# A change to a kernel

A Trainium2 kernel in Tile for eight cores. Each change is traced through the code before it is run; then its result is given, and at the end why.

## The inputs

From the reference program:

~~~python
kernel_name = 'mk_flamingo_gated_d1_seqx_r4_ec1fc5'
~~~

The reference program's inputs, by name, type and shape, before any split over the cores:

~~~text
x: bfloat16 [32, 256, 256]
ctx_1024: bfloat16 [32, 77, 256]
g_xattn: bfloat16 [1]
g_ffn: bfloat16 [1]
L0_xattn_ln_g: bfloat16 [256]
L0_xattn_ln_b: bfloat16 [256]
L0_xattn_w_in: bfloat16 [1024, 256]
L0_xattn_wp_w1: bfloat16 [128, 256]
L0_xattn_wp_b1: bfloat16 [128]
L0_xattn_wp_ln_g: bfloat16 [128]
L0_xattn_wp_ln_b: bfloat16 [128]
L0_xattn_wp_w2: bfloat16 [3, 128]
L0_xattn_wp_b2: bfloat16 [3]
L0_xattn_w_out: bfloat16 [256, 1024]
L0_xattn_b_out: bfloat16 [256]
L0_ffn_Wq: bfloat16 [256, 256]
L0_ffn_Wk: bfloat16 [256, 256]
L0_ffn_Wv: bfloat16 [256, 256]
L0_ffn_Wo: bfloat16 [256, 256]
L0_ffn_Wff: bfloat16 [256, 256]
~~~

## The kernel

This version passes the check below. Parts that the changes do not touch are left out, as marked.

~~~python
import contextlib
import numpy as np
import concourse.bass as bass
from concourse import mybir
from concourse.libnrt import (
    PhysicalAddress,
    get_dma_mask_from_physical,
    logical_to_physical_core_id,
)
BF = mybir.dt.bfloat16
F32 = mybir.dt.float32
I32 = mybir.dt.int32
ALU = mybir.AluOpType
ACT = mybir.ActivationFunctionType
AX = mybir.AxisListType
NB = 4
M = 77
H = 8
NTOK = 8192.0
NCTX = 32.0 * 77.0
CH = ("core_a", "core_b", "hbm")
def input_shard_spec():
    return {
        "x": (CH, None, None),
        "ctx_1024": (CH, None, None),
    }
# ... lines 27 to 55 left out
        engines = [e for e in range(16) if mask >> e & 1][:8]
# ... lines 57 to 64 left out
def kernel(tc, ins, outs):
    nc = tc.nc
    V, S, G, T = nc.vector, nc.scalar, nc.gpsimd, nc.tensor
# ... lines 68 to 70 left out
    with contextlib.ExitStack() as es:
# ... lines 72 to 74 left out
        psB = es.enter_context(tc.psum_pool(name="psB", bufs=4))
        dr = es.enter_context(tc.tile_pool(name="dr", bufs=1, space=bass.MemoryType.DRAM))
        def big():
            return psA.tile([128, 1024], F32, name="big")
        def mm():
            return psB.tile([128, 512], F32, name="mm")
        def st():
            return mm()
        def q4(name, shape, dt=BF):
            return wk.tile(shape, dt, name=name, tag="q4", bufs=14)
        gat = cp.tile([128, NB, 8, 512], BF, name="gat")
        g8 = cp.tile([128, 8, 2, 260], BF, name="g8")
# ... lines 87 to 94 left out
        xs = cp.tile([128, NB, 2, 256], BF, name="xs")
        ctab = cp.tile([128, 400], F32, name="ctabs")
        gb = cp.tile([128, 2, 256], BF, name="gb")
        cx = cp.tile([M, NB, 256], BF, name="cx")
# ... lines 99 to 104 left out
        win = q4("win", [128, H, 256])
# ... lines 106 to 108 left out
        gg = cp.tile([128, 2], BF, name="gg")
        G.dma_start(out=gg[:, 0:1], in_=ins["g_xattn"][:].partition_broadcast(128))
        G.dma_start(out=gg[:, 1:2], in_=ins["g_ffn"][:].partition_broadcast(128))
        w1 = cp.tile([128, 256], BF, name="w1")
        nc.sync.dma_start(out=w1[:], in_=ins["L0_xattn_wp_w1"][:, :])
        wqkv = cp.tile([128, 3, 2, 256], BF, name="wqkv")
        for i, n in enumerate(("Wq", "Wk", "Wv")):
            nc.sync.dma_start(out=wqkv[:, i], in_=ins["L0_ffn_" + n].rearrange("(k p) c -> p k c", k=2))
        wof = cp.tile([128, 2, 512], BF, name="wof")
        nc.sync.dma_start(out=wof[:, :, 0:256], in_=ins["L0_ffn_Wo"].rearrange("(k p) c -> p k c", k=2))
        wff = cp.tile([128, 2, 256], BF, name="wff")
        nc.sync.dma_start(out=wff[:], in_=ins["L0_ffn_Wff"].rearrange("(k p) c -> p k c", k=2))
        wpr = cp.tile([8, 3, 128], BF, name="wpr")
        for i, n in enumerate(("wp_b1", "wp_ln_g", "wp_ln_b")):
            nc.sync.dma_start(out=wpr[:, i], in_=ins["L0_xattn_" + n][:].partition_broadcast(8))
        w2 = cp.tile([8, 3, 128], BF, name="w2")
        nc.sync.dma_start(out=w2[:], in_=ins["L0_xattn_wp_w2"][:, :].partition_broadcast(8))
        b2 = cp.tile([8, 3], BF, name="b2")
        nc.sync.dma_start(out=b2[:], in_=ins["L0_xattn_wp_b2"][:].partition_broadcast(8))
        bo = cp.tile([128, 256], BF, name="bo")
        nc.sync.dma_start(out=bo[:], in_=ins["L0_xattn_b_out"][:].partition_broadcast(128))
        adummy = cp.tile([1, 2], F32, name="adummy")
        V.memset(adummy[:], 0.0)
        S.activation(adummy[:, 1:2], adummy[:, 0:1], ACT.Exp)
        cpow = cp.tile([128, 2, 32], F32, name="cpow")
        V.memset(cpow[:, 0], -0.5)
        V.memset(cpow[:, 1], 0.5)
        ones_b = cp.tile([128, 1], BF, name="ones_b")
        V.memset(ones_b[:], 1.0)
        mean_b = cp.tile([128, 1], BF, name="mean_b")
        V.memset(mean_b[:], 1.0 / 128.0)
        ones8 = cp.tile([8, 128], F32, name="ones8")
        V.memset(ones8[:], 1.0)
        y = cp.tile([128, NB * 2, 258], BF, name="y")
        G.memset(y[:, :, 256:258], 1.0)
        pay = cp.tile([128, 2, 260], BF, name="pay")
        G.memset(pay[:], 0.0)
        tg = cp.tile([128, 2], F32, name="tg")
        def rsqrt(o, i, col=0):
            p, n = o.shape[0], o.shape[1]
            G.tensor_tensor(o, i, cpow[0:p, col, 0:n], op=ALU.pow)
        def newton(o, i, tmp):
            y0, a, c = tmp
            V.tensor_scalar(a.bitcast(I32), i.bitcast(I32), 1, None, op0=ALU.logical_shift_right)
            V.tensor_scalar(y0.bitcast(I32), a.bitcast(I32), -1, 0x5F3759DF, op0=ALU.mult, op1=ALU.add)
            V.scalar_tensor_tensor(a, y0, -0.5, y0, op0=ALU.mult, op1=ALU.mult)
            V.tensor_tensor(c, a, i, op=ALU.mult)
            V.scalar_tensor_tensor(y0, c, 1.5, y0, op0=ALU.add, op1=ALU.mult)
            V.scalar_tensor_tensor(a, y0, -0.5, y0, op0=ALU.mult, op1=ALU.mult)
            V.tensor_tensor(c, a, i, op=ALU.mult)
            V.scalar_tensor_tensor(o, c, 1.5, y0, op0=ALU.add, op1=ALU.mult)
        def ln_stats(xin, ntile, rows, double, tagn):
            mv = wk.tile([128, 4, 2], F32, name="mv", tag=tagn + "mv")
            bs = wk.tile([128, 4, 6], F32, name="bs", tag=tagn + "bs")
            for t in range(ntile):
                V.bn_stats(bs[0:rows, t], xin[:, t, :])
            for t in range(ntile):
                V.bn_aggr(mv[0:rows, t], bs[0:rows, t])
            rs = wk.tile([128, 5, 4], F32, name="rs", tag=tagn + "rs")
            vv = rs[0:rows, 1, 0:ntile]
            if double:
                V.tensor_scalar(vv, mv[0:rows, 0:ntile, 1], 1.0 + 1e-5, 1e-10, op0=ALU.mult, op1=ALU.add)
            else:
                V.tensor_scalar(vv, mv[0:rows, 0:ntile, 1], 1e-5, None, op0=ALU.add)
            newton(rs[0:rows, 0, 0:ntile], vv, [rs[0:rows, k, 0:ntile] for k in (2, 3, 4)])
            return mv, rs[:, 0]
        def ln_apply(o, xin, ntile, rows, mv, rs):
            for t in range(ntile):
                V.tensor_scalar(o[:, t, :], xin[:, t, :], mv[0:rows, t, 0:1], rs[0:rows, t : t + 1], op0=ALU.subtract, op1=ALU.mult)
        def ln_apply_act(o, xin, ntile, rows, mv, rs, tagn):
            nb = wk.tile([128, 4], F32, name="nb", tag=tagn + "nb")
            V.scalar_tensor_tensor(nb[0:rows, 0:ntile], mv[0:rows, 0:ntile, 0], -1.0, rs[0:rows, 0:ntile], op0=ALU.mult, op1=ALU.mult)
            for t in range(ntile):
                S.activation(o[:, t, :], xin[:, t, :], ACT.Identity, scale=rs[0:rows, t : t + 1], bias=nb[0:rows, t : t + 1])
        fill = cp.tile([128, 512], BF, name="fill")
        V.memset(fill[:], 0.0)
        def warm(p, n):
            for _ in range(n):
                T.matmul(p[:, 0:512], fill[:, 0:128], fill[:], start=True, stop=True)
        def keep(n, pool=mm):
            warm(pool(), n)
        cb = cp.tile([128, 384], BF, name="cb")
        G.tensor_copy(cb[:], ctab[:, 0:384])
        ident = cb[:, 0:128]
        tmat = cb[:, 0:256]
        offd = cb[:, 256:384]
        e77, ones_f = (ctab[:, c : c + 1] for c in (387, 388))
        qmask, qone, kmask = ([ctab[:, c + e : c + e + 1] for e in range(2)] for c in (390, 392, 394))
        S.activation(tg[:], gg[:], ACT.Tanh)
        WT = cp.tile([128, 2, H, 2, 128], BF, name="WT")
        wT, wcT = WT[:, :, :, 0], WT[:, :, :, 1]
        wbar = cp.tile([128, 2, H], BF, name="wbar")
        def w_in_part(k, q, on_act):
            for c in range(2):
                h0 = 4 * q + 2 * c
                p = mm()
                for i in range(2):
                    T.matmul(p[:, i * 256 : i * 256 + 256], win[:, h0 + i, k * 128 : k * 128 + 128], tmat, start=True, stop=True)
                o = WT[:, k, h0 : h0 + 2].rearrange("p h s c -> p (h s c)")
                if on_act:
                    S.copy(o, p[:])
                else:
                    V.tensor_copy(o, p[:])
        yh = [q4("yh", [128, 4, 256]) for g in range(2)]
        yc = cp.tile([M, NB, 256], BF, name="yc")
        ych = q4("ych", [M, NB, 256])
        cps = big()
        warm(cps, 16)
        def y_scale(g):
            yb = y[:, 4 * g : 4 * g + 4, 0:256]
            V.tensor_tensor(yh[g][:], yh[g][:], gb[:, 0:1, :].to_broadcast([128, 4, 256]), op=ALU.mult)
            V.tensor_tensor(yb, yh[g][:], gb[:, 1:2, :].to_broadcast([128, 4, 256]), op=ALU.add)
        def cov(g):
            for t in range(4 * g, 4 * g + 4):
                for mh in range(2):
                    T.matmul(cps[:, mh * 512 : mh * 512 + 257], y[:, t, mh * 128 : mh * 128 + 128], y[:, t, 0:257], start=(t == 0), stop=(t == 7))
        csq = cp.tile([M, 4, NB], F32, name="csq")
        nbc = cp.tile([M, 2, NB], F32, name="nbc")
        with tc.high_priority():
            xg = [xs[:, 2 * g : 2 * g + 2].rearrange("p b j d -> p (b j) d") for g in range(2)]
            for b in range(NB):
                scc = wk.tile([M, 256], BF, name="scc")
                S.activation(scc[:], cx[:, b], ACT.Square, accum_out=csq[:, 0, b : b + 1])
                scc = wk.tile([M, 256], BF, name="scc")
                S.activation(scc[:], cx[:, b], ACT.Copy, accum_out=csq[:, 1, b : b + 1])
            mv0 = ln_stats(xg[0], 4, 128, True, "l1")
            ln_apply(yh[0], xg[0], 4, 128, *mv0)
            mv1 = ln_stats(xg[1], 4, 128, True, "l1")
            ln_apply_act(yh[1], xg[1], 4, 128, *mv1, "l1")
            V.scalar_tensor_tensor(csq[:, 2], csq[:, 1], 1.0 / 65536.0, csq[:, 1], op0=ALU.mult, op1=ALU.mult)
            V.scalar_tensor_tensor(csq[:, 2], csq[:, 0], 1.0 / 256.0, csq[:, 2], op0=ALU.mult, op1=ALU.subtract)
            V.tensor_scalar(csq[:, 2], csq[:, 2], 0.0, 1e-5, op0=ALU.max, op1=ALU.add)
            rsqrt(nbc[:, 0], csq[:, 2])
            y_scale(0)
            cov(0)
            V.scalar_tensor_tensor(nbc[:, 1], csq[:, 1], -1.0 / 256.0, nbc[:, 0], op0=ALU.mult, op1=ALU.mult)
            for b in range(NB):
                S.activation(ych[:, b], cx[:, b], ACT.Identity, scale=nbc[:, 0, b : b + 1], bias=nbc[:, 1, b : b + 1])
            y_scale(1)
            cov(1)
            V.tensor_tensor(ych[:], ych[:], gb[0:M, 0:1, :].to_broadcast([M, NB, 256]), op=ALU.mult)
            V.tensor_tensor(yc[:], ych[:], gb[0:M, 1:2, :].to_broadcast([M, NB, 256]), op=ALU.add)
            ps = st()
            for k in range(2):
                for b in range(NB):
                    T.matmul(ps[:, k : k + 1], yc[:, b, k * 128 : k * 128 + 128], ones_b[0:M], start=(b == 0), stop=(b == NB - 1))
            S.copy(pay[:, :, 0:257], cps[:].rearrange("p (a b) -> p a b", a=2)[:, :, 0:257])
            S.copy(pay[:, :, 257], ps[:, 0:2])
            inc = cc.remote_dma_broadcast_einops(
                g8[:].rearrange("p r a b -> p r (a b)"), pay[:].rearrange("p a b -> p (a b)"), remote_sem=cc.sems[0], repeat="R p f -> S p R f"
            )
            cc.wait_inc(cc.sems[0], inc, acquire=[g8[:]])
        for k in range(2):
            for q in range(2):
                w_in_part(k, q, True)
        ps = st()
        for k in range(2):
            for h in range(H):
                T.matmul(ps[:, k * 8 + h : k * 8 + h + 1], win[:, h, k * 128 : k * 128 + 128], mean_b[:], start=True, stop=True)
        S.copy(wbar[:].rearrange("p k h -> p (k h)"), ps[:, 0:16])
        def y_transposed(b):
            yT = wk.tile([128, 2, 256], BF, name="yT", bufs=4)
            p = psB.tile([128, 2, 256], BF, name="trp2", tag="mm")
            for k in range(2):
                for j in range(2):
                    T.transpose(p[:, k, j * 128 : j * 128 + 128], y[:, 2 * b + j, k * 128 : k * 128 + 128], ident)
            V.tensor_copy(yT[:], p[:])
            return yT
        yTs = [y_transposed(0), y_transposed(1)]
        ycT = cp.tile([128, 2, NB, M], BF, name="ycT")
        ycp = psB.tile([128, 2, NB, 128], BF, name="ycp", tag="mm")
        for b in range(NB):
            for k in range(2):
                T.transpose(ycp[:, k, b, 0:M], yc[:, b, k * 128 : k * 128 + 128], ident[0:M, 0:M])
        V.tensor_copy(ycT[:], ycp[:, :, :, 0:M])
        def head_stats(ps, n, outs_inv, outs_ratio, tagn):
            sq = wk.tile([128, 128], F32, name="hsq", tag=tagn + "a", bufs=1)
            V.tensor_copy(sq[:, 0 : 2 * n], ps[:, 0 : 2 * n])
            t = wk.tile([128, 5, 64], F32, name="hst", tag=tagn + "b", bufs=1)
            t0, t1, y0, a, c = (t[:, k, 0:n] for k in range(5))
            i, mu = sq[:, 0:n], sq[:, n : 2 * n]
            V.tensor_scalar(a.bitcast(I32), i.bitcast(I32), 1, None, op0=ALU.logical_shift_right)
            V.tensor_tensor(t0, mu, mu, op=ALU.mult)
            V.tensor_scalar(y0.bitcast(I32), a.bitcast(I32), -1, 0x5F3759DF, op0=ALU.mult, op1=ALU.add)
            V.scalar_tensor_tensor(t0, t0, -128.0, i, op0=ALU.mult, op1=ALU.add)
            V.scalar_tensor_tensor(a, y0, -0.5, y0, op0=ALU.mult, op1=ALU.mult)
            V.tensor_scalar(t0, t0, 1.0 / 127.0, 0.0, op0=ALU.mult, op1=ALU.max)
            V.tensor_tensor(c, a, i, op=ALU.mult)
            V.tensor_scalar(t1, t0, 1.0, None, op0=ALU.add)
            V.scalar_tensor_tensor(y0, c, 1.5, y0, op0=ALU.add, op1=ALU.mult)
            V.reciprocal(t1, t1)
            V.scalar_tensor_tensor(a, y0, -0.5, y0, op0=ALU.mult, op1=ALU.mult)
            V.tensor_scalar(t0, t0, 1.0, 2.0, op0=ALU.min, op1=ALU.mult)
            V.tensor_tensor(c, a, i, op=ALU.mult)
            for o, lo, hi, rows in outs_inv:
                V.scalar_tensor_tensor(o, c[0:rows, lo:hi], 1.5, y0[0:rows, lo:hi], op0=ALU.add, op1=ALU.mult)
            for o, lo, hi, rows in outs_ratio:
                V.tensor_tensor(o, t0[0:rows, lo:hi], t1[0:rows, lo:hi], op=ALU.mult)
        fq, sqqs, mix, rqd = {}, {}, {}, {}
        def query(b, q, sq_on_act):
            if q == 0:
                fq[b] = q4("fq", [128, H, 256])
                sqqs[b] = q4("sqq", [128, H, 256])
            for c in range(2):
                h0 = q * 4 + c * 2
                f, s = fq[b][:, h0 : h0 + 2, :], sqqs[b][:, h0 : h0 + 2, :]
                p = mm()
                for i in range(2):
                    for k in range(2):
                        T.matmul(p[:, i * 256 : i * 256 + 256], wT[:, k, h0 + i], yTs[b][:, k], start=(k == 0), stop=(k == 1))
                S.copy(f.rearrange("p h n -> p (h n)"), p[:])
                V.tensor_tensor(s, f, f, op=ALU.mult)
        def query_norms(ps, b, n):
            c0 = (b % 2) * 16
            for j in range(2):
                for h in range(H):
                    c = c0 + h * 2 + j
                    T.matmul(ps[:, c : c + 1], sqqs[b][:, h, j * 128 : j * 128 + 128], ones_b[:], start=True, stop=True)
                for k in range(2):
                    T.matmul(ps[:, n + c0 : n + c0 + 16].rearrange("p (h j) -> p j h", j=2)[:, j], yTs[b][:, k, j * 128 : j * 128 + 128], wbar[:, k], start=(k == 0), stop=(k == 1))
        def query_rows(rr, g):
            pt = psB.tile([64, 128], BF, name="rrp", tag="mm")
            T.transpose(pt[:], rr[:], ident)
            rT = wk.tile([64, 128], BF, name="rT")
            V.tensor_copy(rT[:], pt[:])
            d = None
            if g == 1:
                d = dr.tile([64, 128], BF, name="rqd")
                nc.sync.dma_start(out=d[:, :], in_=rT[:])
            for i in range(2):
                b = 2 * g + i
                mix[b] = q4("mix", [78, H, 256])
                nc.sync.dma_start(out=mix[b][77:78].rearrange("o h (j n) -> o (h j) n", j=2), in_=rT[32 + 16 * i : 48 + 16 * i, :])
                rqd[b] = q4("rqb", [M, H, 256])
                if g == 1:
                    nc.sync.dma_start(out=rqd[b][:], in_=d[16 * i : 16 * i + 16, :].flatten().rearrange("(h n) -> h n", h=H).partition_broadcast(M))
                    continue
                for h0 in range(0, H, 2):
                    r = mm()
                    for k in range(4):
                        c = i * 16 + h0 * 2 + k
                        T.matmul(r[0:M, k * 128 : k * 128 + 128], ident[0:64, c : c + 1].to_broadcast([64, M]), rT[:], start=True, stop=True)
                    S.copy(rqd[b][:, h0 : h0 + 2].rearrange("p h n -> p (h n)"), r[0:M, :])
        fkT = cp.tile([128, H, NB, 78], BF, name="fkT")
        sqks = []
        def keys(hp):
            p = big()
            for i in range(2):
                for k in range(2):
                    T.matmul(p[:, i * 512 : i * 512 + NB * M], wT[:, k, 2 * hp + i], ycT[:, k].rearrange("p b m -> p (b m)"), start=(k == 0), stop=(k == 1))
            S.copy(
                fkT[:, 2 * hp : 2 * hp + 2, :, 0:M],
                p[:].rearrange("p (i c) -> p i c", i=2)[:, :, 0 : NB * M].rearrange("p i (b m) -> p i b m", b=NB),
            )
            if hp % 2 == 1:
                s = q4("sqk", [128, H // 2, NB, M])
                sl = fkT[:, 2 * hp - 2 : 2 * hp + 2, :, 0:M]
                V.tensor_tensor(s[:], sl, sl, op=ALU.mult)
                sqks.append(s)
        rkA = cp.tile([78, 32], F32, name="rkA")
        G.memset(rkA[:], 0.0)
        kr = cp.tile([M, 32], BF, name="kr")
        def key_norms(ps):
            for b in range(NB):
                for h in range(H):
                    c = 32 + b * 8 + h
                    T.matmul(ps[0:M, c : c + 1], sqks[h // 4][:, h % 4, b], ones_b[:], start=True, stop=True)
            for b in range(NB):
                for k in range(2):
                    T.matmul(ps[0:M, 96 + b * 8 : 104 + b * 8], ycT[:, k, b], wbar[:, k], start=(k == 0), stop=(k == 1))
        def first_stats(ps):
            rr = wk.tile([128, 64], BF, name="rr")
            head_stats(
                ps, 64, [(rr[:, 0:32], 0, 32, 128), (rkA[0:M, :], 32, 64, M)], [(rr[:, 32:64], 0, 32, 128), (kr[:], 32, 64, M)], "hs"
            )
            return rr
        def second_stats(ps):
            rr = wk.tile([128, 64], BF, name="rr")
            head_stats(ps, 32, [(rr[:, 0:32], 0, 32, 128)], [(rr[:, 32:64], 0, 32, 128)], "hs")
            return rr
        def key_sums():
            ps = st()
            for k in range(2):
                for b in range(NB):
                    T.matmul(ps[:, k * 32 + b * 8 : k * 32 + b * 8 + 8], yc[:, b, k * 128 : k * 128 + 128], kr[:, b * 8 : b * 8 + 8], start=True, stop=True)
            us = cp.tile([128, 2, NB, H], BF, name="us")
            S.copy(us[:].rearrange("p k b h -> p (k b h)"), ps[:, 0:64])
            return us
        def key_rows(us):
            ps = st()
            for h in range(H):
                for k in range(2):
                    T.matmul(ps[:, h * 4 : h * 4 + 4], wT[:, k, h], us[:, k, :, h], start=(k == 0), stop=(k == 1))
            S.copy(fkT[:, :, :, 77], ps[:, 0:32].rearrange("p (h b) -> p h b", h=H))
        woT = cp.tile([128, H, 256], BF, name="woT")
        w1T = cp.tile([128, 2, 128], BF, name="w1T")
        def w_out_part(o, q):
            p = psB.tile([128, 4, 128], BF, name="trp", tag="mm")
            for i in range(4):
                h = q * 4 + i
                T.transpose(p[:, i], wout[:, o, h * 128 : h * 128 + 128], ident)
            S.copy(woT[:, q * 4 : q * 4 + 4, o * 128 : o * 128 + 128], p[:])
        def w1_part():
            p = psB.tile([128, 4, 128], BF, name="trp", tag="mm")
            for k in range(2):
                T.transpose(p[:, k], w1[:, k * 128 : k * 128 + 128], ident)
            S.copy(w1T[:], p[:, 0:2])
        def wff_part():
            wo_T = cp.tile([128, 2, 256], BF, name="wo_T")
            p = psB.tile([128, 4, 128], BF, name="trp", tag="mm")
            for r in range(2):
                for c in range(2):
                    T.transpose(p[:, c * 2 + r], wof[:, r, c * 128 : c * 128 + 128], ident)
            S.copy(wo_T[:], p[:].rearrange("p (c r) f -> p c (r f)", c=2))
            p = mm()
            for r in range(2):
                for c in range(2):
                    T.matmul(p[:, r * 256 : r * 256 + 256], wo_T[:, c, r * 128 : r * 128 + 128], wff[:, c], start=(c == 0), stop=(c == 1))
            S.copy(wof[:, :, 256:512], p[:].rearrange("p (r f) -> p r f", r=2))
        cs = cp.tile([128, 2, 260], BF, name="cs")
        qkg = cp.tile([128, 2, H], BF, name="qkg")
        h1 = cp.tile([8, 128], F32, name="h1")
        hbs = cp.tile([8, 6], F32, name="hbs")
        hmv = cp.tile([8, 4], F32, name="hmv")
        l3 = cp.tile([8, 3, 128], F32, name="l3")
        lg = cp.tile([8, 4], F32, name="lg")
        we = cp.tile([8, 8], F32, name="we")
        aw = cp.tile([8, 2], F32, name="aw")
        dA = cp.tile([8, 2, 8], F32, name="dA")
        ab = cp.tile([78, 2, 8], F32, name="ab")
        sc = cp.tile([78, NB, 8], F32, name="sc")
        pq = cp.tile([128, H], F32, name="pq")
        ss = cp.tile([8, 2], F32, name="ss")
        dec = cp.tile([8, 1], F32, name="dec")
        def covariance_sum():
            csum = big()
            for a in range(2):
                for r in range(8):
                    T.matmul(csum[:, a * 512 : a * 512 + 260], ident, g8[:, r, a], start=(r == 0), stop=(r == 7))
            S.copy(cs[:], csum[:].rearrange("p (a b) -> p a b", a=2)[:, :, 0:260])
        def global_means():
            ps = st()
            for h in range(H):
                for k in range(2):
                    T.matmul(ps[:, 2 * h : 2 + 2 * h], wT[:, k, h], cs[:, k, 256:258], start=(k == 0), stop=(k == 1))
            V.tensor_scalar(qkg[:, 0], ps[:, 0:16].rearrange("p (h c) -> p c h", c=2)[:, 0], 1.0 / NTOK, None, op0=ALU.mult)
            V.tensor_scalar(qkg[:, 1], ps[:, 0:16].rearrange("p (h c) -> p c h", c=2)[:, 1], 1.0 / NCTX, None, op0=ALU.mult)
            ps = st()
            for k in range(2):
                T.matmul(ps[0:8, 0:128], qkg[:, k], w1T[:, k], start=(k == 0), stop=(k == 1))
            V.tensor_tensor(h1[:], ps[0:8, 0:128], wpr[:, 0], op=ALU.add)
        cw = q4("cw", [128, 2, 1024])
        fm = q4("fm", [128, 2, H, 128])
        def corr_left(mh):
            p = big()
            for c in range(2):
                for k in range(2):
                    T.matmul(p[:, c * 512 : c * 512 + 512].rearrange("p (h d) -> p h d", h=4), cs[:, k, mh * 128 : mh * 128 + 128], wcT[:, k, c * 4 : c * 4 + 4], start=(k == 0), stop=(k == 1))
            S.copy(cw[:, mh], p[:])
        def corr_right():
            p = big()
            for h in range(H):
                for k in range(2):
                    T.matmul(p[:, h * 128 : h * 128 + 128], wcT[:, k, h], cw[:, k, h * 128 : h * 128 + 128], start=(k == 0), stop=(k == 1))
            V.scalar_tensor_tensor(fm[:, 0], p[:].rearrange("p (h d) -> p h d", h=H), 1.0 / NTOK, offd.unsqueeze(1).to_broadcast([128, H, 128]), op0=ALU.mult, op1=ALU.mult)
            V.tensor_tensor(fm[:, 1], fm[:, 0], fm[:, 0], op=ALU.mult)
        def corr_norm():
            ps = st()
            for h in range(H):
                T.matmul(ps[:, h : h + 1], fm[:, 1, h], ones_b[:], start=True, stop=True)
            V.tensor_copy(pq[:], ps[:, 0:8])
            ps = st()
            T.matmul(ps[0:8, 0:1], pq[:], ones_f, start=True, stop=True)
            V.tensor_copy(ss[:, 0:1], ps[0:8, 0:1])
            rsqrt(ss[:, 1:2], ss[:, 0:1], 1)
            S.activation(dec[:], ss[:, 1:2], ACT.Exp, scale=-5.0 / 16384.0)
        def mlp_steps():
            yield V.bn_stats(hbs[:], h1[:])
            yield V.bn_aggr(hmv[:, 0:2], hbs[:])
            yield V.tensor_scalar(hmv[:, 2:3], hmv[:, 1:2], 1e-5, None, op0=ALU.add)
            rsqrt(hmv[:, 3:4], hmv[:, 2:3])
            yield
            yield V.tensor_scalar(h1[:], h1[:], hmv[:, 0:1], hmv[:, 3:4], op0=ALU.subtract, op1=ALU.mult)
            yield V.tensor_tensor(h1[:], h1[:], wpr[:, 1], op=ALU.mult)
            yield V.tensor_tensor(h1[:], h1[:], wpr[:, 2], op=ALU.add)
            yield V.scalar_tensor_tensor(l3[:], h1[:].unsqueeze(1).to_broadcast([8, 3, 128]), 0.0, w2[:], op0=ALU.max, op1=ALU.mult)
            yield V.tensor_reduce(lg[:, 0:3], l3[:], axis=AX.X, op=ALU.add)
            yield V.tensor_tensor(lg[:, 0:3], lg[:, 0:3], b2[:], op=ALU.add)
            yield V.tensor_reduce(lg[:, 3:4], lg[:, 0:3], axis=AX.X, op=ALU.max, negate=True)
            S.activation(we[:, 0:3], lg[:, 0:3], ACT.Exp, bias=lg[:, 3:4], accum_out=we[:, 3:4])
            yield
            yield V.reciprocal(we[:, 4:5], we[:, 3:4])
            yield V.tensor_tensor(we[:, 4:5], we[:, 4:5], tg[0:8, 0:1], op=ALU.mult)
        def head_scales():
            V.scalar_tensor_tensor(aw[:, 0:1], we[:, 1:2], dec[:], we[:, 0:1], op0=ALU.mult, op1=ALU.add)
            V.tensor_copy(aw[:, 1:2], we[:, 2:3])
            V.tensor_scalar(aw[:], aw[:], we[:, 4:5], None, op0=ALU.mult)
            for c in range(2):
                V.tensor_scalar(dA[:, c], ctab[0:8, 0:8], aw[:, c : c + 1], None, op0=ALU.mult)
            ps = st()
            T.matmul(ps[:, 0:16], ones8[:], dA[:].rearrange("p a b -> p (a b)"), start=True, stop=True)
            V.tensor_copy(ab[:].rearrange("p a b -> p (a b)"), ps[0:78, 0:16])
            V.tensor_tensor(sc[:], rkA[:].rearrange("p (b h) -> p b h", b=NB), ab[:, 0:1, :].to_broadcast([78, NB, 8]), op=ALU.mult)
            V.scalar_tensor_tensor(sc[:], ab[:, 1:2, :].to_broadcast([78, NB, 8]), e77[0:78], sc[:], op0=ALU.mult, op1=ALU.add)
        def similarity(b, q):
            for c in range(2):
                p = mm()
                h0 = q * 4 + c * 2
                for i in range(2):
                    T.matmul(p[0:M, i * 256 : i * 256 + 256], fkT[:, h0 + i, b, 0:M], fq[b][:, h0 + i], start=True, stop=True)
                V.tensor_tensor(mix[b][0:M, h0 : h0 + 2].rearrange("p h n -> p (h n)"), p[0:M, :], rqd[b][:, h0 : h0 + 2].rearrange("p h n -> p (h n)"), op=ALU.mult)
        vz = [cp.tile([128, 2, 16, 32], BF, name=f"vz{i}") for i in range(2)]
        G.tensor_scalar(bo[:], bo[:], tg[:, 0:1], None, op0=ALU.mult)
        for b in range(NB):
            G.tensor_tensor(xs[:, b], xs[:, b], bo[:].unsqueeze(1).to_broadcast([128, 2, 256]), op=ALU.add)
        for i in range(2):
            G.memset(vz[i][:], 0.0)
        w1_part()
        with tc.high_priority(400):
            covariance_sum()
            corr_left(0)
            corr_left(1)
            global_means()
            corr_right()
            corr_norm()
            for _ in mlp_steps():
                pass
        for hp in range(4):
            keys(hp)
        query(0, 0, False)
        query(0, 1, False)
        query(1, 0, False)
        query(1, 1, False)
        qn0 = mm()
        V.memset(qn0[:, 0:128], 0.0)
        key_norms(qn0)
        query_norms(qn0, 0, 64)
        query_norms(qn0, 1, 64)
        rr0 = first_stats(qn0)
        query_rows(rr0, 0)
        us = key_sums()
        with tc.high_priority(200):
            head_scales()
        key_rows(us)
# ... lines 553 to 559 left out
        def second_half():
            qn1 = mm()
            query_norms(qn1, 2, 32)
            query_norms(qn1, 3, 32)
            query_rows(second_stats(qn1), 1)
        x1s, xls, xlTs, qTs, kTs, vvs, vws = {}, {}, {}, {}, {}, {}, {}
        def attend_values(b, q):
            if q == 0:
                vws[b] = q4("vw", [78, H, 256])
            for c in range(2):
                p = mm()
                h0 = q * 4 + c * 2
                for i in range(2):
                    T.matmul(p[0:78, i * 256 : i * 256 + 256], fkT[:, h0 + i, b], woT[:, h0 + i], start=True, stop=True)
                for i in range(2):
                    S.activation(vws[b][:, h0 + i], p[0:78, i * 256 : i * 256 + 256], ACT.Copy, scale=sc[:, b, h0 + i : h0 + i + 1])
        pos, x1st = {}, {}
        def attend_out(b, j):
            vw = vws[b]
            if j == 0:
                pos[b] = mm()
            for h in range(H):
                T.matmul(pos[b][:, j * 256 : j * 256 + 256], mix[b][:, h, j * 128 : j * 128 + 128], vw[:, h], start=(h == 0), stop=(h == H - 1))
        def residual(b):
            x1 = cp.tile([128, 2, 256], BF, name=f"x1_{b}")
            V.tensor_tensor(x1[:], pos[b][:].rearrange("p (j d) -> p j d", j=2), xs[:, b], op=ALU.add)
            x1s[b] = x1
            xls[b] = ln_stats(x1, 2, 128, False, "l2")
        def attend_norm(b):
            xl = wk.tile([128, 2, 256], BF, name="xl")
            ln_apply(xl, x1s[b], 2, 128, *xls[b])
            xlTs[b] = xl
        def attend_transposed(b):
            xl = xlTs[b]
            xlT = wk.tile([128, 2, 256], BF, name="xlT")
            p = psB.tile([128, 2, 256], BF, name="trp2", tag="mm")
            for k in range(2):
                for j in range(2):
                    T.transpose(p[:, k, j * 128 : j * 128 + 128], xl[:, j, k * 128 : k * 128 + 128], ident)
            S.copy(xlT[:], p[:])
            xlTs[b] = xlT
        prj = {}
        def project_mm(b, i):
            xlT = xlTs[b]
            p = prj[b, i] = mm()
            for m in range(2):
                for k in range(2):
                    if i < 2:
                        T.matmul(p[:, m * 256 : m * 256 + 256], wqkv[:, i, k, m * 128 : m * 128 + 128], xlT[:, k], start=(k == 0), stop=(k == 1))
                    else:
                        T.matmul(p[:, m * 256 : m * 256 + 256], xlT[:, k, m * 128 : m * 128 + 128], wqkv[:, 2, k], start=(k == 0), stop=(k == 1))
        def project_out(b, i):
            p = prj[b, i]
            if i == 2:
                vvs[b] = cp.tile([128, 2, 256], BF, name=f"vv{b}")
                S.copy(vvs[b][:].rearrange("p j n -> p (j n)"), p[:])
                return
            dst = (qTs, kTs)[i][b] = cp.tile([128, 2, 2, 256], BF, name=f"{'qk'[i]}T{b}")
# ... lines 618 to 638 left out
        def exps(b, m, e):
            et = Es[b, m, e] = q4("E", [128, 4, 2, 256])
            for g in range(2):
                S.activation(et[:, 2 * g : 2 * g + 2].rearrange("p i k n -> p (i k n)"), scs[b, m, e, g][:], ACT.Exp)
        def fold(b, m, e):
            if e == 0:
                t1s[b, m] = wk.tile([128, 2, 8, 128], BF, name="t1")
            ev = Es[b, m, e][:].rearrange("p i k n -> p (i k) n")
            V.tensor_tensor(t1s[b, m][:, e], ev[:, :, 0:128], ev[:, :, 128:256], op=ALU.add)
        prs = {}
        rsums = cp.tile([128, NB, 2, 16], F32, name="rsums")
        good = cp.tile([128, NB], F32, name="good")
        flags = cp.tile([1, NB], I32, name="flags")
        def check(b0, b1):
            n = (b1 - b0) * 32
            rs = rsums[:, b0:b1].rearrange("p b m g -> p (b m g)")
            ok = wk.tile([128, 3 * 32], F32, name="ok")
            V.tensor_scalar(ok[:, 0:n], rs, 1e-30, None, op0=ALU.is_gt)
            V.scalar_tensor_tensor(ok[:, 0:n], rs, 1e30, ok[:, 0:n], op0=ALU.is_lt, op1=ALU.mult, accum_out=good[:, b0 : b0 + 1])
            p = mm()
            T.matmul(p[0:1, 0:1], good[:, b0 : b0 + 1], ones_f, start=True, stop=True)
            V.tensor_scalar(flags[:, b0 : b0 + 1], p[0:1, 0:1], 128.0 * n - 0.5, None, op0=ALU.is_lt)
        def guarded(b0, b1):
# ... lines 662 to 667 left out
            for b in range(b0, b1):
                with tc.If(flag != 0, preferred_fallthrough_block=False):
                    for m in range(2):
                        for e in range(2):
                            scores(b, m, e)
                            et = Es[b, m, e] = ef[e]
                            for g in range(2):
                                p = scs[b, m, e, g][:].rearrange("p (c n) -> p c n", n=256)
                                nm = wk.tile([128, 4], F32, name="nm", bufs=1)
# ... lines 677 to 691 left out
        def row_sums(b, m):
            t1 = t1s[b, m][:].rearrange("p e g n -> p (e g) n")
            pr = prs[b, m] = mm()
            for c in range(4):
                T.matmul(pr[:], ident, t1[:, :, c * 32 : c * 32 + 32], start=(c == 0), stop=(c == 3))
        def values(b, m):
# ... lines 698 to 701 left out
            rm = wk.tile([128, 2, 4, 2], F32, name="rin")
# ... lines 703 to 725 left out
        gdummy = cp.tile([1, 1], F32, name="gdummy")
        def ffn_in(b, zt=None):
            zTs[b] = zt if zt is not None else wk.tile([128, 2, 256], BF, name="zT")
            V.tensor_copy(zTs[b][:, :, :].rearrange("p m n -> p (m n)"), pzs[b][:])
        def ffn_mm(b, j):
            p = pws[b, j] = pws[b, j] if (b, j) in pws and b == 3 else mm()
            for m in range(2):
                T.matmul(p[:], zTs[b][:, m, j * 128 : j * 128 + 128], wof[:, m], start=(m == 0), stop=(m == 1))
        def ffn_norms(b, j):
            if b not in r1s:
                r1 = wk.tile([128, 4, 2], F32, name="r1", bufs=4)
                nsq = wk.tile([128, 2, 2], F32, name="nsq", bufs=4)
                r1s[b] = (r1, nsq)
                wzs[b] = wk.tile([128, 2, 256], BF, name="wz", bufs=4)
            for c in range(2):
                scr = wk.tile([128, 256], BF, name="scr")
                S.activation(scr[:], pws[b, j][:, c * 256 : c * 256 + 256], ACT.Square, accum_out=r1s[b][1][:, c, j : j + 1])
        def ffn_keep(b, j):
            V.tensor_copy(wzs[b][:, j], pws[b, j][:, 256:512])
        def ffn_scale(b):
            r1, nsq = r1s[b]
            V.tensor_scalar(r1[:, 0], nsq[:, 0], 1e-24, 1e-24, op0=ALU.max, op1=ALU.mult)
            V.scalar_tensor_tensor(r1[:, 0], r1[:, 0], 1e-37, nsq[:, 1], op0=ALU.max, op1=ALU.max)
            rsqrt(r1[:, 1], r1[:, 0])
        def table_of_gelu(src):
            S.activation(gdummy[:], src, ACT.Gelu)
        def ffn_gelu(b):
            r1, _ = r1s[b]
            x2 = x1s[b]
            for j in range(2):
                ge = wk.tile([128, 256], BF, name="ge")
                w = wzs[b][:, j] if b < 3 else pws[b, j][:, 256:512]
                S.activation(ge[:], w, ACT.Gelu, scale=r1[:, 1, j : j + 1])
                V.scalar_tensor_tensor(x2[:, j], ge[:], tg[:, 1:2], x1s[b][:, j], op0=ALU.mult, op1=ALU.add)
        def deliver(b):
            x2 = x1s[b]
            _send_to_rank0(
                tc, cc, lambda r, b=b: gat[:, b, r], x2[:].rearrange("p j d -> p (j d)"), cc.sems[1 + b], (gat[:, b], 7 * 8)
            )
            with tc.If(pid == 0):
                nc.sync.dma_start(out=out[b].rearrange("(p j) d -> p (j d)", j=2), in_=x2[:].rearrange("p j d -> p (j d)"))
                nc.sync.dma_start(
                    out=out.rearrange("(r c) (p j) d -> c p r (j d)", c=NB, j=2)[b][:, 1:8], in_=gat[:, b, 1:8]
                )
        slots = {}
        def at(t, f, *args):
            slots.setdefault(t, []).append((f, args))
        s0 = [9, 13, 17, 21]
        p0 = [0, 2, 6, 10]
# ... lines 775 to 786 left out
        at(0, similarity, 1, 1)
        at(0, lambda: yTs.append(y_transposed(2)))
        at(0, lambda: yTs.append(y_transposed(3)))
        at(0, query, 2, 0, True)
        at(1, query, 2, 1, True)
        at(2, query, 3, 0, True)
        at(2, query, 3, 1, True)
        at(2, second_half)
        for b in (2, 3):
            at(p0[b] - 3, similarity, b, 0)
# ... lines 797 to 840 left out
~~~

## The check

Each version is built for the chip and then run in the instruction-level simulator with its race detector on. The run must end, and the outputs must be finite and agree with the reference within bounds. A version can fail by a data race, a semaphore race, a deadlock, NaN or inf, wrong values, a read of memory that it has not written, or a refusal by the build. The simulator fills memory that was never written with NaN and refuses most reads of bytes that still belong to an earlier tile. Tile gives a tile its slot at its first write; tiles of one tag take their slots in the order in which the code first writes them, while other ready work may be reordered; a deadlock over slots is found when the kernel is built.

## Change 1, to the kernel above

~~~diff
--- before.py
+++ after.py
@@ -194,21 +194,19 @@
         offd = cb[:, 256:384]
         e77, ones_f = (ctab[:, c : c + 1] for c in (387, 388))
         qmask, qone, kmask = ([ctab[:, c + e : c + e + 1] for e in range(2)] for c in (390, 392, 394))
-        S.activation(tg[:], gg[:], ACT.Tanh)
         WT = cp.tile([128, 2, H, 2, 128], BF, name="WT")
         wT, wcT = WT[:, :, :, 0], WT[:, :, :, 1]
         wbar = cp.tile([128, 2, H], BF, name="wbar")
-        def w_in_part(k, q, on_act):
+        win_ps = []
+        def w_in_mm(i):
+            k, h0 = i // 4, 2 * (i % 4)
+            p = mm()
+            win_ps.append(p)
             for c in range(2):
-                h0 = 4 * q + 2 * c
-                p = mm()
-                for i in range(2):
-                    T.matmul(p[:, i * 256 : i * 256 + 256], win[:, h0 + i, k * 128 : k * 128 + 128], tmat, start=True, stop=True)
-                o = WT[:, k, h0 : h0 + 2].rearrange("p h s c -> p (h s c)")
-                if on_act:
-                    S.copy(o, p[:])
-                else:
-                    V.tensor_copy(o, p[:])
+                T.matmul(p[:, c * 256 : c * 256 + 256], win[:, h0 + c, k * 128 : k * 128 + 128], tmat, start=True, stop=True)
+        def w_in_out(i):
+            k, h0 = i // 4, 2 * (i % 4)
+            S.copy(WT[:, k, h0 : h0 + 2].rearrange("p h s c -> p (h s c)"), win_ps[i][:])
         yh = [q4("yh", [128, 4, 256]) for g in range(2)]
         yc = cp.tile([M, NB, 256], BF, name="yc")
         ych = q4("ych", [M, NB, 256])
@@ -224,30 +222,25 @@
                     T.matmul(cps[:, mh * 512 : mh * 512 + 257], y[:, t, mh * 128 : mh * 128 + 128], y[:, t, 0:257], start=(t == 0), stop=(t == 7))
         csq = cp.tile([M, 4, NB], F32, name="csq")
         nbc = cp.tile([M, 2, NB], F32, name="nbc")
-        with tc.high_priority():
-            xg = [xs[:, 2 * g : 2 * g + 2].rearrange("p b j d -> p (b j) d") for g in range(2)]
+        xgs = [xs[:, 2 * g : 2 * g + 2].rearrange("p b j d -> p (b j) d") for g in range(2)]
+        def ctx_sums():
             for b in range(NB):
                 scc = wk.tile([M, 256], BF, name="scc")
                 S.activation(scc[:], cx[:, b], ACT.Square, accum_out=csq[:, 0, b : b + 1])
                 scc = wk.tile([M, 256], BF, name="scc")
                 S.activation(scc[:], cx[:, b], ACT.Copy, accum_out=csq[:, 1, b : b + 1])
-            mv0 = ln_stats(xg[0], 4, 128, True, "l1")
-            ln_apply(yh[0], xg[0], 4, 128, *mv0)
-            mv1 = ln_stats(xg[1], 4, 128, True, "l1")
-            ln_apply_act(yh[1], xg[1], 4, 128, *mv1, "l1")
+        def ctx_stats():
             V.scalar_tensor_tensor(csq[:, 2], csq[:, 1], 1.0 / 65536.0, csq[:, 1], op0=ALU.mult, op1=ALU.mult)
             V.scalar_tensor_tensor(csq[:, 2], csq[:, 0], 1.0 / 256.0, csq[:, 2], op0=ALU.mult, op1=ALU.subtract)
             V.tensor_scalar(csq[:, 2], csq[:, 2], 0.0, 1e-5, op0=ALU.max, op1=ALU.add)
             rsqrt(nbc[:, 0], csq[:, 2])
-            y_scale(0)
-            cov(0)
-            V.scalar_tensor_tensor(nbc[:, 1], csq[:, 1], -1.0 / 256.0, nbc[:, 0], op0=ALU.mult, op1=ALU.mult)
+        def ctx_apply():
             for b in range(NB):
                 S.activation(ych[:, b], cx[:, b], ACT.Identity, scale=nbc[:, 0, b : b + 1], bias=nbc[:, 1, b : b + 1])
-            y_scale(1)
-            cov(1)
+        def ctx_scale():
             V.tensor_tensor(ych[:], ych[:], gb[0:M, 0:1, :].to_broadcast([M, NB, 256]), op=ALU.mult)
             V.tensor_tensor(yc[:], ych[:], gb[0:M, 1:2, :].to_broadcast([M, NB, 256]), op=ALU.add)
+        def send_sums():
             ps = st()
             for k in range(2):
                 for b in range(NB):
@@ -258,14 +251,12 @@
                 g8[:].rearrange("p r a b -> p r (a b)"), pay[:].rearrange("p a b -> p (a b)"), remote_sem=cc.sems[0], repeat="R p f -> S p R f"
             )
             cc.wait_inc(cc.sems[0], inc, acquire=[g8[:]])
-        for k in range(2):
-            for q in range(2):
-                w_in_part(k, q, True)
-        ps = st()
-        for k in range(2):
-            for h in range(H):
-                T.matmul(ps[:, k * 8 + h : k * 8 + h + 1], win[:, h, k * 128 : k * 128 + 128], mean_b[:], start=True, stop=True)
-        S.copy(wbar[:].rearrange("p k h -> p (k h)"), ps[:, 0:16])
+        def w_in_means():
+            ps = st()
+            for k in range(2):
+                for h in range(H):
+                    T.matmul(ps[:, k * 8 + h : k * 8 + h + 1], win[:, h, k * 128 : k * 128 + 128], mean_b[:], start=True, stop=True)
+            S.copy(wbar[:].rearrange("p k h -> p (k h)"), ps[:, 0:16])
         def y_transposed(b):
             yT = wk.tile([128, 2, 256], BF, name="yT", bufs=4)
             p = psB.tile([128, 2, 256], BF, name="trp2", tag="mm")
@@ -274,13 +265,14 @@
                     T.transpose(p[:, k, j * 128 : j * 128 + 128], y[:, 2 * b + j, k * 128 : k * 128 + 128], ident)
             V.tensor_copy(yT[:], p[:])
             return yT
-        yTs = [y_transposed(0), y_transposed(1)]
+        yTs = []
         ycT = cp.tile([128, 2, NB, M], BF, name="ycT")
-        ycp = psB.tile([128, 2, NB, 128], BF, name="ycp", tag="mm")
-        for b in range(NB):
-            for k in range(2):
-                T.transpose(ycp[:, k, b, 0:M], yc[:, b, k * 128 : k * 128 + 128], ident[0:M, 0:M])
-        V.tensor_copy(ycT[:], ycp[:, :, :, 0:M])
+        def ctx_transposed():
+            ycp = psB.tile([128, 2, NB, 128], BF, name="ycp", tag="mm")
+            for b in range(NB):
+                for k in range(2):
+                    T.transpose(ycp[:, k, b, 0:M], yc[:, b, k * 128 : k * 128 + 128], ident[0:M, 0:M])
+            V.tensor_copy(ycT[:], ycp[:, :, :, 0:M])
         def head_stats(ps, n, outs_inv, outs_ratio, tagn):
             sq = wk.tile([128, 128], F32, name="hsq", tag=tagn + "a", bufs=1)
             V.tensor_copy(sq[:, 0 : 2 * n], ps[:, 0 : 2 * n])
@@ -305,19 +297,23 @@
             for o, lo, hi, rows in outs_ratio:
                 V.tensor_tensor(o, t0[0:rows, lo:hi], t1[0:rows, lo:hi], op=ALU.mult)
         fq, sqqs, mix, rqd = {}, {}, {}, {}
-        def query(b, q, sq_on_act):
-            if q == 0:
+        def query_mm(b, c):
+            h0 = c * 2
+            if c == 0:
                 fq[b] = q4("fq", [128, H, 256])
                 sqqs[b] = q4("sqq", [128, H, 256])
-            for c in range(2):
-                h0 = q * 4 + c * 2
-                f, s = fq[b][:, h0 : h0 + 2, :], sqqs[b][:, h0 : h0 + 2, :]
-                p = mm()
-                for i in range(2):
-                    for k in range(2):
-                        T.matmul(p[:, i * 256 : i * 256 + 256], wT[:, k, h0 + i], yTs[b][:, k], start=(k == 0), stop=(k == 1))
-                S.copy(f.rearrange("p h n -> p (h n)"), p[:])
-                V.tensor_tensor(s, f, f, op=ALU.mult)
+            p = mm()
+            for i in range(2):
+                for k in range(2):
+                    T.matmul(p[:, i * 256 : i * 256 + 256], wT[:, k, h0 + i], yTs[b][:, k], start=(k == 0), stop=(k == 1))
+            S.copy(fq[b][:, h0 : h0 + 2, :].rearrange("p h n -> p (h n)"), p[:])
+        def query_sq(b, c):
+            f, q = fq[b][:, 2 * c : 2 * c + 2, :], sqqs[b][:, 2 * c : 2 * c + 2, :]
+            V.tensor_tensor(q, f, f, op=ALU.mult)
+        def query(b, q):
+            for c in (2 * q, 2 * q + 1):
+                query_mm(b, c)
+                query_sq(b, c)
         def query_norms(ps, b, n):
             c0 = (b % 2) * 16
             for j in range(2):
@@ -360,11 +356,11 @@
                 fkT[:, 2 * hp : 2 * hp + 2, :, 0:M],
                 p[:].rearrange("p (i c) -> p i c", i=2)[:, :, 0 : NB * M].rearrange("p i (b m) -> p i b m", b=NB),
             )
-            if hp % 2 == 1:
-                s = q4("sqk", [128, H // 2, NB, M])
-                sl = fkT[:, 2 * hp - 2 : 2 * hp + 2, :, 0:M]
-                V.tensor_tensor(s[:], sl, sl, op=ALU.mult)
-                sqks.append(s)
+        def keys_sq(q):
+            s = q4("sqk", [128, H // 2, NB, M])
+            sl = fkT[:, 4 * q : 4 * q + 4, :, 0:M]
+            V.tensor_tensor(s[:], sl, sl, op=ALU.mult)
+            sqks.append(s)
         rkA = cp.tile([78, 32], F32, name="rkA")
         G.memset(rkA[:], 0.0)
         kr = cp.tile([M, 32], BF, name="kr")
@@ -445,7 +441,7 @@
             for a in range(2):
                 for r in range(8):
                     T.matmul(csum[:, a * 512 : a * 512 + 260], ident, g8[:, r, a], start=(r == 0), stop=(r == 7))
-            S.copy(cs[:], csum[:].rearrange("p (a b) -> p a b", a=2)[:, :, 0:260])
+            V.tensor_copy(cs[:], csum[:].rearrange("p (a b) -> p a b", a=2)[:, :, 0:260])
         def global_means():
             ps = st()
             for h in range(H):
@@ -459,19 +455,25 @@
             V.tensor_tensor(h1[:], ps[0:8, 0:128], wpr[:, 0], op=ALU.add)
         cw = q4("cw", [128, 2, 1024])
         fm = q4("fm", [128, 2, H, 128])
-        def corr_left(mh):
-            p = big()
-            for c in range(2):
-                for k in range(2):
-                    T.matmul(p[:, c * 512 : c * 512 + 512].rearrange("p (h d) -> p h d", h=4), cs[:, k, mh * 128 : mh * 128 + 128], wcT[:, k, c * 4 : c * 4 + 4], start=(k == 0), stop=(k == 1))
-            S.copy(cw[:, mh], p[:])
-        def corr_right():
-            p = big()
-            for h in range(H):
-                for k in range(2):
-                    T.matmul(p[:, h * 128 : h * 128 + 128], wcT[:, k, h], cw[:, k, h * 128 : h * 128 + 128], start=(k == 0), stop=(k == 1))
-            V.scalar_tensor_tensor(fm[:, 0], p[:].rearrange("p (h d) -> p h d", h=H), 1.0 / NTOK, offd.unsqueeze(1).to_broadcast([128, H, 128]), op0=ALU.mult, op1=ALU.mult)
-            V.tensor_tensor(fm[:, 1], fm[:, 0], fm[:, 0], op=ALU.mult)
+        def corr_left(c):
+            for mh in range(2):
+                p = mm()
+                for k in range(2):
+                    T.matmul(p[:].rearrange("p (h d) -> p h d", h=4), cs[:, k, mh * 128 : mh * 128 + 128], wcT[:, k, c * 4 : c * 4 + 4], start=(k == 0), stop=(k == 1))
+                o = cw[:, mh, c * 512 : c * 512 + 512]
+                if mh == 0:
+                    S.copy(o, p[:])
+                else:
+                    V.tensor_copy(o, p[:])
+        def corr_right(c):
+            p = mm()
+            for i in range(4):
+                h = 4 * c + i
+                for k in range(2):
+                    T.matmul(p[:, i * 128 : i * 128 + 128], wcT[:, k, h], cw[:, k, h * 128 : h * 128 + 128], start=(k == 0), stop=(k == 1))
+            f0, f1 = (fm[:, k, 4 * c : 4 * c + 4] for k in range(2))
+            V.scalar_tensor_tensor(f0, p[:].rearrange("p (h d) -> p h d", h=4), 1.0 / NTOK, offd.unsqueeze(1).to_broadcast([128, 4, 128]), op0=ALU.mult, op1=ALU.mult)
+            V.tensor_tensor(f1, f0, f0, op=ALU.mult)
         def corr_norm():
             ps = st()
             for h in range(H):
@@ -518,33 +520,76 @@
                     T.matmul(p[0:M, i * 256 : i * 256 + 256], fkT[:, h0 + i, b, 0:M], fq[b][:, h0 + i], start=True, stop=True)
                 V.tensor_tensor(mix[b][0:M, h0 : h0 + 2].rearrange("p h n -> p (h n)"), p[0:M, :], rqd[b][:, h0 : h0 + 2].rearrange("p h n -> p (h n)"), op=ALU.mult)
         vz = [cp.tile([128, 2, 16, 32], BF, name=f"vz{i}") for i in range(2)]
+        for i in range(2):
+            G.memset(vz[i][:], 0.0)
+        ET = mybir.EngineType
+        with tc.manual_schedule(engines={ET.PE, ET.Activation, ET.DVE}):
+            ctx_sums()
+            S.activation(tg[:], gg[:], ACT.Tanh)
+            mv0 = ln_stats(xgs[0], 4, 128, True, "l1")
+            ln_apply(yh[0], xgs[0], 4, 128, *mv0)
+            mv1 = ln_stats(xgs[1], 4, 128, True, "l1")
+            for i in range(4):
+                w_in_mm(i)
+            w_in_out(0)
+            w_in_out(1)
+            ln_apply_act(yh[1][:, 2:4], xgs[1][:, 2:4], 2, 128, mv1[0][:, 2:4], mv1[1][:, 2:4], "l1")
+            ctx_stats()
+            ln_apply(yh[1], xgs[1], 2, 128, *mv1)
+            y_scale(0)
+            cov(0)
+            V.scalar_tensor_tensor(nbc[:, 1], csq[:, 1], -1.0 / 256.0, nbc[:, 0], op0=ALU.mult, op1=ALU.mult)
+            ctx_apply()
+            y_scale(1)
+            cov(1)
+            w_in_out(2)
+            ctx_scale()
+            send_sums()
+            w_in_out(3)
+            for i in range(4, 8):
+                w_in_mm(i)
+                w_in_out(i)
+            yTs.append(y_transposed(0))
+            yTs.append(y_transposed(1))
+            ctx_transposed()
+            w_in_means()
+            w1_part()
+            for hp in range(4):
+                keys(hp)
+            keys_sq(0)
+            query_mm(0, 0)
+            query_mm(0, 1)
+            keys_sq(1)
+            covariance_sum()
+            query_sq(0, 0)
+            query_mm(0, 2)
+            query_mm(0, 3)
+            corr_left(0)
+            query_sq(0, 1)
+            corr_left(1)
+            query_mm(1, 0)
+            corr_right(0)
+            global_means()
+            corr_right(1)
+            query_mm(1, 1)
+            for _ in mlp_steps():
+                pass
+            corr_norm()
+            query_sq(0, 2)
+            query_sq(0, 3)
+            query_mm(1, 2)
+            query_mm(1, 3)
+            for c in range(4):
+                query_sq(1, c)
+            qn0 = mm()
+            V.memset(qn0[:, 0:128], 0.0)
+            key_norms(qn0)
+            query_norms(qn0, 0, 64)
+            query_norms(qn0, 1, 64)
+            rr0 = first_stats(qn0)
         G.tensor_scalar(bo[:], bo[:], tg[:, 0:1], None, op0=ALU.mult)
         for b in range(NB):
             G.tensor_tensor(xs[:, b], xs[:, b], bo[:].unsqueeze(1).to_broadcast([128, 2, 256]), op=ALU.add)
-        for i in range(2):
-            G.memset(vz[i][:], 0.0)
-        w1_part()
-        with tc.high_priority(400):
-            covariance_sum()
-            corr_left(0)
-            corr_left(1)
-            global_means()
-            corr_right()
-            corr_norm()
-            for _ in mlp_steps():
-                pass
-        for hp in range(4):
-            keys(hp)
-        query(0, 0, False)
-        query(0, 1, False)
-        query(1, 0, False)
-        query(1, 1, False)
-        qn0 = mm()
-        V.memset(qn0[:, 0:128], 0.0)
-        key_norms(qn0)
-        query_norms(qn0, 0, 64)
-        query_norms(qn0, 1, 64)
-        rr0 = first_stats(qn0)
         query_rows(rr0, 0)
         us = key_sums()
         with tc.high_priority(200):
@@ -787,10 +832,10 @@
         at(0, similarity, 1, 1)
         at(0, lambda: yTs.append(y_transposed(2)))
         at(0, lambda: yTs.append(y_transposed(3)))
-        at(0, query, 2, 0, True)
-        at(1, query, 2, 1, True)
-        at(2, query, 3, 0, True)
-        at(2, query, 3, 1, True)
+        at(0, query, 2, 0)
+        at(1, query, 2, 1)
+        at(2, query, 3, 0)
+        at(2, query, 3, 1)
         at(2, second_half)
         for b in (2, 3):
             at(p0[b] - 3, similarity, b, 0)
~~~

### Trace

1. Hunks in order.
   - Tanh to `tg` moves. `w_in_part` splits into `w_in_mm(i)` and `w_in_out(i)`, with PSUM tiles (tag `mm`, 4 slots) held in `win_ps`.
   - The high-priority block becomes `ctx_sums`, `ctx_stats`, `ctx_apply`, `ctx_scale` and `send_sums`.
   - `w_in_means`, `ctx_transposed` and an empty `yTs` replace inline code.
   - `query` splits into `query_mm` and `query_sq`, and the fourth argument goes.
   - `keys_sq(q)` leaves `keys`.
   - `covariance_sum` evacuates on VectorE.
   - `corr_left(c)` and `corr_right(c)` use `mm` halves instead of `big`.
   - The `vz` memsets move up. A `manual_schedule` region fixes the order of PE, ACT and DVE. The `bo`/`xs` adds follow it.
   - The `at(..., query, ...)` calls lose an argument.

2. Does `w_in_mm`/`w_in_out` still fill all of `WT`? i=0 gives k=0, h0=0; i=3 gives k=0, h0=6; i=4 gives k=1, h0=0; i=7 gives k=1, h0=6. Each tile gets two 256-column products, 512 fp32, which is one bank, and `WT[:, k, h0 : h0 + 2]` holds 2·2·128 = 512 elements. Eight tiles cover 2 × 8 heads. `S.copy(WT[:, k, h0 : h0 + 2]...win_ps[i][:])` uses the matching index, so the layout is the old one.

3. Can the `mm` slots deadlock under a fixed order? Walk the code order and count live tiles.
   - `w_in_mm(0..3)`: 4 live. `w_in_out(0)`, `w_in_out(1)`: 2 live.
   - `cov` writes `cps`, a `big` tile, so no `mm` slot is taken.
   - `w_in_out(2)`: 1 live. `send_sums` takes `st()`: 2 live, and its `S.copy(pay[:, :, 257], ps[:, 0:2])` ends that one. `w_in_out(3)`: 0 live.
   - i=4..7 are each written and evacuated at once. `trp2` twice, `ycp`, the means and `trp` are each evacuated inside their own function.
   - `query_mm`, `corr_left`, `corr_right`, `global_means` and `corr_norm` also evacuate before returning. `qn0` is live until `first_stats`, alone.
   
   The peak is 4, and each new tile's slot is released by an instruction earlier in the code. The fifth tile needs `w_in_out(0)`, which precedes it. A rotating use of slots works too: w4 needs w1 freed, w5 needs w2, w6 needs w3, all issued earlier.

4. Can the three fixed orders wait on each other? Every reader stands after its writer in code order, so code order itself is a schedule if no operand is consumed early. The tight places:
   - ACT `w_in_out(0)` waits on PE, which waits on `win` (DMA) and `cb` (GpSimd copy, outside the region).
   - `ln_apply_act` waits on the DVE `nb`, issued after `ln_stats`.
   - `ctx_apply` waits on `nbc[:, 1]` (DVE), which waits on the GpSimd `rsqrt`, which waits on `ctx_stats` (DVE, earlier).
   - `y_scale(1)` waits on ACT's yh[1] tiles 2 and 3, ahead of `ctx_apply` on ACT.
   - The `cov(1)` matmuls wait on `y_scale(1)`, and the `pay` copies on `cov(1)`.
   
   No back edge appears. GpSimd and the DMA queues are not fixed, and their inputs all come from earlier code.

5. Are the `yh[1]` halves complete and disjoint? ACT gets `yh[1][:, 2:4]`, `xgs[1][:, 2:4]`, `mv1[0][:, 2:4]`, `mv1[1][:, 2:4]` with ntile 2, so t=0,1 maps to 2,3. Inside, `mv[0:rows, 0:ntile, 0]` and `rs[0:rows, 0:ntile]` are slices of those slices, and `nb` columns 0:2 are written before being read. DVE then does `ln_apply(yh[1], xgs[1], 2, ...)`, tiles 0 and 1. All four tiles are written before `y_scale(1)`. `mv0` has its last reader before `mv1` is written, so even one slot would serve.

6. Could `big` tiles jam? First-write order: `cps` (already written by `warm`), keys 0 to 3, `csum`. `cps` is released by the `pay` copy in `send_sums`, which precedes `keys(0)`. Each keys tile is copied out at once. Even one slot would do.

7. q4, 14 slots. First writes: `win`, whatever the left-out lines add, yh0, yh1, `ych`, sqk0, fq0, sqk1, sqq0, `cw`, fq1, `fm`, sqq1, then mix0, rqb0, mix1, rqb1. sqq0 is first written at `query_sq(0, 0)`, after sqk1, and by then `yh` and `ych` are dead after `ctx_scale`. `win` dies at `w_in_means`. Named tiles through sqq1 number 12, of which four are dead before sqk0. There is room for the four that follow and a few hidden ones. Later order is unchanged.

8. Do the halved correlations keep their indices? `corr_left(0)` writes `cw[:, 0, 0:512]` and `cw[:, 1, 0:512]`; heads 0..3 of `wcT` match. `corr_right(0)` reads `cw[:, k, h * 128...]` for h=0..3, both k, all written. c=1 gives columns 512..1023 and h=4..7. `fm[:, 0]` and `fm[:, 1]` get 4 heads per call, `offd` is broadcast to [128, 4, 128], and `corr_norm` runs after both.
   Accumulation: four groups share one bank in `corr_right`, but each opens only after the previous one ended. The Trainium skill's PSUM page says `first_mm` clears bits, not data, so finished groups survive. The scalar op has one PSUM input and VectorE writes bf16 to SBUF, which is legal.

9. Reads of unwritten bytes? `tg` is written by Tanh in the region. Its readers are the last `mlp_steps` line, the `bo` scaling after the region, and the later FFN. `wbar` comes from `w_in_means`, before `query_norms`. `w1T` comes from `w1_part`, before `global_means`. `ycT` precedes `keys`. `keys_sq(0)` and `keys_sq(1)` read fkT heads 0..3 and 4..7 after all four `keys`; `sqks` gets them in index order. `sqqs[0]` columns 0..3 and `sqqs[1]` are all squared before `query_norms`. `yTs` has two entries by then, and `at(0, ...)` appends 2 and 3. `qn0` is zeroed first, as before.

10. `xs` is updated by GpSimd after the region and read by `bn_stats` and `ln_apply` within it. Tile tracks that overwrite across engines. The `pay` broadcast and `cc.wait_inc(cc.sems[0], inc, acquire=[g8[:]])` keep their order, and `covariance_sum` reads g8 after the acquire in code. Each core sends before its own wait, so cores do not block each other.

11. Callers: all four printed `at(..., query, ...)` lines pass three arguments fewer the flag, as `query(b, q)` takes. `w_in_part` has no printed caller left. The left-out lines 553 to 559, 775 to 786 and 797 to 840 cannot be judged. How `manual_schedule` treats GpSimd work and the remote wait inside it is not printed either.

12. Weighing: no certain fault was found. The riskiest new access is the four held `win_ps` banks with `send_sums` asking for a fifth. It is closed by `w_in_out(0)` and `w_in_out(1)`, which stand before `ln_apply_act(yh[1][:, 2:4], ...)`. The remaining risk is a slot or ordering deadlock through the region's unseen rules. The forecast is a pass.

Verdict before the run: it passes the check (chance of passing: 77 in 100).

### Result

The version passed the check.

## Why change 1 passed

A near version read memory that it had not written, or went out of bounds:

~~~text
concourse.bass_interp.WorkerFailure: Worker process crashed during simulation: 1 (exit code 1), 2 (exit code 1), 4 (exit code 1), 5 (exit code 1), 6 (exit code 1), 7 (exit code 1), 8 (exit code 1)
Worker 1 raised RuntimeError: Attempt to read data for sbuf tensor tg_168 (id: 30) accessed memory that's uninitialized
(The other workers' errors are in this exception's `raised`, and on stderr.)
~~~

From that version to this one:

~~~diff
--- before.py
+++ after.py
@@ -521,7 +521,4 @@
                 V.tensor_tensor(mix[b][0:M, h0 : h0 + 2].rearrange("p h n -> p (h n)"), p[0:M, :], rqd[b][:, h0 : h0 + 2].rearrange("p h n -> p (h n)"), op=ALU.mult)
         vz = [cp.tile([128, 2, 16, 32], BF, name=f"vz{i}") for i in range(2)]
-        G.tensor_scalar(bo[:], bo[:], tg[:, 0:1], None, op0=ALU.mult)
-        for b in range(NB):
-            G.tensor_tensor(xs[:, b], xs[:, b], bo[:].unsqueeze(1).to_broadcast([128, 2, 256]), op=ALU.add)
         for i in range(2):
             G.memset(vz[i][:], 0.0)
@@ -591,4 +588,7 @@
             query_norms(qn0, 1, 64)
             rr0 = first_stats(qn0)
+        G.tensor_scalar(bo[:], bo[:], tg[:, 0:1], None, op0=ALU.mult)
+        for b in range(NB):
+            G.tensor_tensor(xs[:, b], xs[:, b], bo[:].unsqueeze(1).to_broadcast([128, 2, 256]), op=ALU.add)
         query_rows(rr0, 0)
         us = key_sums()
~~~

The change moves the `tg` write, `S.activation(tg[:], gg[:], ACT.Tanh)`, from far up the kernel into the manually scheduled region. The most breakable point is a reader of `tg` left above that write. Tile builds dependencies from the accesses already traced, so a read written earlier in the code has no write to wait for and gets no edge, whatever engine order the region fixes.

In the passing version `G.tensor_scalar(bo[:], bo[:], tg[:, 0:1], None, op0=ALU.mult)` stands after the region, below `rr0 = first_stats(qn0)`, so Tanh precedes it and GpSimd waits for ScalarE. The near version had that line and the `xs` adds above the `vz` memsets, ahead of the region. Its message, uninitialized data in `tg_168`, names the tensor but no instruction. The moved lines are the only difference between the two versions, and the scaling is the only one of them that reads `tg`, so the GpSimd scaling is the reader. The kernel before the change had the scaling below an earlier Tanh, which protected it.

The same placement carries a second danger. `G.tensor_tensor(xs[:, b], xs[:, b], bo[:]...)` above the region would make `ln_stats(xgs[0], ...)` read x with the gated bias already added. That was not run to an output. In the passing version the adds come after every `xgs` read, and Tile orders them behind those reads.

On a chip. No chip run of this version is shown, and a pass in the simulator leaves that open.

The trace in hindsight. The forecast was right. Step 9 decided it: Tanh writes `tg` inside the region and "the `bo` scaling after the region" reads it; step 10 covers `xs` the same way. Step 12 ranked the held `win_ps` banks as riskiest, while the near version's run shows `tg` was the sharper point. The recount of four `mm` slots and of 12 `q4` names through sqq1 holds. Step 1 has one slip: it says that the fourth argument of `query` goes, but `query(b, q, sq_on_act)` takes three and loses the third; nothing later rests on it. 

The pass settles the doubts in steps 11 and 12 for this build and simulator run: `manual_schedule` with GpSimd work and the remote wait inside it caused no deadlock. Those doubts, and step 7's allowance for "a few hidden ones", rested on left-out lines or unprinted builder behaviour.

To carry over. When a write is moved down into a scheduled region, find every reader on every engine, including GpSimd code outside the region, and check that each still stands below the write in code order; for in-place updates nearby, check that they stay below the reads that need the old value.
